# A change to a kernel

A Trainium2 kernel in Tile for eight cores. Each change is traced through the code before it is run; then its result is given, and at the end why.

## The inputs

From the reference program:

~~~python
kernel_name = 'mk_flamingo_gated_d1_seqx_r4_fad4f6'
~~~

The reference program's inputs, by name, type and shape, before any split over the cores:

~~~text
x: bfloat16 [8, 512, 256]
ctx_1024: bfloat16 [8, 512, 256]
g_xattn: bfloat16 [1]
g_ffn: bfloat16 [1]
L0_ffn_wq: bfloat16 [256, 256]
L0_ffn_wk: bfloat16 [256, 256]
L0_ffn_wv: bfloat16 [256, 256]
L0_ffn_wo: bfloat16 [256, 256]
L0_ffn_w_router: bfloat16 [256, 8]
L0_ffn_wg: bfloat16 [8, 256, 704]
L0_ffn_wu: bfloat16 [8, 256, 704]
L0_ffn_wd: bfloat16 [8, 704, 256]
L0_ffn_g1: bfloat16 [256]
L0_ffn_g2: bfloat16 [256]
~~~

## The kernel

This version passes the check below. Lines that stand in the diff are not repeated here, as marked.

~~~python
import numpy as np
import ml_dtypes
import concourse.bass as bass
from concourse import mybir
from concourse import dve_ops
F = mybir.ActivationFunctionType
A = mybir.AluOpType
AX = mybir.AxisListType
BF = mybir.dt.bfloat16
F32 = mybir.dt.float32
F16 = mybir.dt.float16
U32 = mybir.dt.uint32
I32 = mybir.dt.int32
ET = mybir.EngineType
C8 = ("core_a", "core_b", "hbm")
PSUM = bass.MemoryType.PSUM
BIG = 3.0e38
LO, HI = 1.0e-32, 1.0e33
HS = (0, 2, 1, 3, 4, 6)
WHY = "counts and offsets of 512 picks over 8 experts: 1..256 and 0..512 by construction"
def input_shard_spec():
    return {"x": (C8, None, None), "ctx_1024": (C8, None, None)}
def _consts():
    p = np.arange(128)
    ident = np.eye(128, dtype=np.float32)
    U = (p[:, None] < p[None, :]).astype(np.float32)
    ones = np.ones((128, 128), np.float32)
    inv = 1.0 / 10000.0 ** (np.arange(0, 16, 2, dtype=np.float32) / 16)
    t = np.arange(512, dtype=np.float32)
    fr = np.einsum("i,j->ij", t, inv).astype(np.float32)
    cos, sin = np.cos(fr), np.sin(fr)
    c16 = np.concatenate([cos, cos], -1).reshape(4, 128, 16).transpose(1, 0, 2).reshape(128, 64)
    s16 = np.concatenate([-sin, sin], -1).reshape(4, 128, 16).transpose(1, 0, 2).reshape(128, 64)
    cb = np.concatenate([U, ones, c16, s16], 1).astype(ml_dtypes.bfloat16)
    i8 = np.tile(np.arange(8, dtype=np.float32), (128, 1))
    mincnt = np.tile(np.repeat(np.array([1.0, 0.0], np.float32), 8), (128, 1))
    cf = np.concatenate([i8, mincnt], 1).astype(np.float32)
    i512 = np.tile(np.arange(512, dtype=np.float16), (128, 1))
    return ident.astype(ml_dtypes.bfloat16), cb, cf, i512
def bcast(ap, dims):
    return bass.AP(ap.tensor, ap.offset, [ap.ap[0]] + list(dims))
def kernel(tc, ins, outs):
    nc = tc.nc
    V, S, T, G, SY = nc.vector, nc.scalar, nc.tensor, nc.gpsimd, nc.sync
    out = outs[0]
    idn, cbn, cfn, ion = _consts()
    idd = nc.inline_tensor(idn, name="idd")
    cbd = nc.inline_tensor(cbn, name="cbd")
    cfd = nc.inline_tensor(cfn, name="cfd")
    iod = nc.inline_tensor(ion, name="iod")
    with tc.sbuf_pool(name="sb", bufs=1) as sb, \
            tc.sbuf_pool(name="wk", bufs=2) as wk, \
            tc.sbuf_pool(name="w1", bufs=1) as w1, \
            tc.sbuf_pool(name="pp", bufs=3) as pp, \
            tc.sbuf_pool(name="xep", bufs=2) as xep, \
            tc.tile_pool(name="pss", bufs=2, space=PSUM) as pss, \
            tc.tile_pool(name="pso", bufs=1, space=PSUM) as pso, \
            tc.tile_pool(name="psm", bufs=2, space=PSUM) as psm:
        x_sb = sb.tile([128, 4, 256], BF, name="x_sb")
        c_sb = sb.tile([128, 4, 256], BF, name="c_sb")
        big = sb.tile([128, 4, 4, 16, 32], BF, name="big", tag="big")
        cp, xn, qp, kp = (big[:, i] for i in range(4))
        ident_t = sb.tile([128, 128], BF, name="ident_t")
        cf = sb.tile([128, 24], F32, name="cf")
        cb = sb.tile([128, 384], BF, name="cb")
        iota = sb.tile([128, 512], F16, name="iota")
        gx = sb.tile([128, 2], BF, name="gx")
        xs = ins["x"][0].rearrange("(t p) d -> p t d", p=128)
        cs_ = ins["ctx_1024"][0].rearrange("(t p) d -> p t d", p=128)
        SY.dma_start(out=x_sb[:, 0:1], in_=xs[:, 0:1])
        S.dma_start(out=c_sb[:, 0:2], in_=cs_[:, 0:2])
        SY.dma_start(out=c_sb[:, 2:4], in_=cs_[:, 2:4])
        S.dma_start(out=ident_t[:], in_=idd[:])
        SY.dma_start(out=x_sb[:, 1:4], in_=xs[:, 1:4])
        ident = ident_t[:]
        warm = sb.tile([128, 1], F32, name="warm")
        mh = sb.tile([128, 1], F32, name="mh")
        V.memset(warm[:], 0.0)
        S.activation(warm[:], warm[:], F.Exp)
        G.memset(mh[:], -0.5)
        def rsqrt(o, v):
            G.tensor_tensor(o, v, bcast(mh[:], [(0, v.free_size())]), A.pow)
        def flat(a):
            return a.rearrange("p t h c -> p (t h) c")
        qzs = [sb.tile([128, 4, 4, 128], BF, name=f"qz{i}") for i in range(3)]
        def qz_zero(i):
            G.memset(qzs[i][:].rearrange("p a b c -> p (a b c)").bitcast(F32), 0.0)
        S.dma_start(out=gx[:, 0:1], in_=bass.AP(ins["g_xattn"], 0, [[0, 128], [1, 1]]))
        S.dma_start(out=gx[:, 1:2], in_=bass.AP(ins["g_ffn"], 0, [[0, 128], [1, 1]]))
        tg = sb.tile([128, 2], F32, name="tg")
        S.activation(tg[:], gx[:], F.Tanh)
        va1 = sb.tile([128, 4, 16, 17], BF, name="va1")
        va2 = sb.tile([128, 4, 16, 17], BF, name="va2")
        SY.dma_start(out=cb[:], in_=cbd[:])
        SY.dma_start(out=cf[:], in_=cfd[:])
        SY.dma_start(out=iota[:], in_=iod[:])
        Umat, ones = cb[:, 0:128], cb[:, 128:256]
        cosv = cb[:, 256:320].rearrange("p (t f) -> p t f", t=4)
        sinv = cb[:, 320:384].rearrange("p (t f) -> p t f", t=4)
        iota8, mincnt = cf[:, 0:8], cf[:, 8:24]
        g12b = sb.tile([128, 2, 2], BF, name="g12b")
        SY.dma_start(out=g12b[:, 0, :], in_=ins["L0_ffn_g1"].rearrange("(k p) -> p k", p=128))
        SY.dma_start(out=g12b[:, 1, :], in_=ins["L0_ffn_g2"].rearrange("(k p) -> p k", p=128))
        g2b = sb.tile([128, 256], BF, name="g2b")
        SY.dma_start(out=g2b[:], in_=bass.AP(ins["L0_ffn_g2"], 0, [[0, 128], [1, 256]]))
        wqkv = sb.tile([128, 2, 768], BF, name="wqkv")
        for i, n in enumerate(("wq", "wk", "wv")):
            SY.dma_start(out=wqkv[:, :, i * 256:(i + 1) * 256], in_=ins["L0_ffn_" + n].rearrange("(k p) n -> p k n", p=128))
        wo = sb.tile([128, 2, 256], BF, name="wo")
        SY.dma_start(out=wo[:], in_=ins["L0_ffn_wo"].rearrange("(k p) n -> p k n", p=128))
        wr = sb.tile([128, 2, 8], BF, name="wr")
        SY.dma_start(out=wr[:], in_=ins["L0_ffn_w_router"].rearrange("(k p) n -> p k n", p=128))
        wg = sb.tile([128, 8, 2, 768], BF, name="wg")
        wu = sb.tile([128, 8, 2, 768], BF, name="wu")
        wd = sb.tile([128, 8, 6, 256], BF, name="wd")
        for e0 in range(0, 8, 4):
            es = slice(e0, e0 + 4)
            SY.dma_start(out=wg[:, es, :, 0:704], in_=ins["L0_ffn_wg"][es].rearrange("e (k p) h -> p e k h", p=128))
            SY.dma_start(out=wu[:, es, :, 0:704], in_=ins["L0_ffn_wu"][es].rearrange("e (k p) h -> p e k h", p=128))
            for e in range(e0, e0 + 4):
                SY.dma_start(out=wd[:, e, 0:5, :], in_=ins["L0_ffn_wd"][e, 0:640].rearrange("(i p) d -> p i d", p=128))
            SY.dma_start(out=wd[0:64, es, 5, :], in_=ins["L0_ffn_wd"][es, 640:704].rearrange("e p d -> p e d"))
        kT = sb.tile([128, 4, 512], BF, name="kT")
        kT2 = sb.tile([128, 4, 512], BF, name="kT2")
        st0 = sb.tile([128, 4, 6], F32, name="st0")
        mv0 = sb.tile([128, 4, 2], F32, name="mv0")
        ve0 = sb.tile([128, 4], F32, name="ve0")
        rs0 = sb.tile([128, 4], F32, name="rs0")
        def ev(E, d, src):
            (S.copy if E is S else V.tensor_copy)(d, src)
        def pad_g(src, dst, g, E):
            ps = psm.tile([128, 4, 128], BF, name="tp", tag="m")
            for t in range(4):
                T.transpose(ps[:, t, :], src[:, t, g * 4:(g + 1) * 4, :].rearrange("p a b -> p (a b)"), ident)
            ev(E, dst[:, g, :], ps[:].rearrange("p t c -> p (t c)"))
        def pad_t(src, dst, t, E, g0=0, g1=4):
            ps = psm.tile([128, 4, 128], BF, name="tp", tag="m")
            for g in range(g0, g1):
                T.transpose(ps[:, g, :], src[:, t, g * 4:(g + 1) * 4, :].rearrange("p a b -> p (a b)"), ident)
            ev(E, dst[:, g0:g1, t * 128:(t + 1) * 128], ps[:, g0:g1])
        def pad_q(src, ph, g0=0, g1=4):
            dst = qzs[ph % 3]
            t = ph % 4
            ps = psm.tile([128, 4, 128], BF, name="tp", tag="m")
            for g in range(g0, g1):
                T.transpose(ps[:, g, :], src[:, t, g * 4:(g + 1) * 4, :].rearrange("p a b -> p (a b)"), ident)
            for j in range(4):
                r = slice(32 * j, 32 * j + 32)
                V.tensor_copy(dst[r, g0:g1, j, :], ps[r, g0:g1])
        def ln0(t):
            V.bn_stats(st0[:, t, :], x_sb[:, t, :])
            V.bn_aggr(mv0[:, t, :], st0[:, t, :])
            V.tensor_scalar(ve0[:, t:t + 1], mv0[:, t, 1:2], 1e-5, None, A.add)
            rsqrt(rs0[:, t:t + 1], ve0[:, t:t + 1])
            V.tensor_scalar(xn[:, t, :, 0:16], x_sb[:, t, :].rearrange("p (h d) -> p h d", d=16), mv0[:, t, 0:1], rs0[:, t:t + 1], A.subtract, A.mult)
        def heads(a):
            return a.rearrange("p (h d) -> p h d", d=16)
        pool_start = tc.manual_schedule(engines={ET.Pool, ET.DVE, ET.PE})
        pool_start.__enter__()
        G.memset(xn[:, 0, :, 16:32], 0.0)
        qz_zero(0)
        V.memset(flat(cp)[:, :, 16:32], 0.0)
        V.memset(flat(cp)[:, :, 16:19], 1.0)
        for t in (2, 3):
            S.copy(cp[:, t, :, 0:16], heads(c_sb[:, t, :]))
        V.bn_stats(st0[:, 0, :], x_sb[:, 0, :])
        V.bn_aggr(mv0[:, 0, :], st0[:, 0, :])
        V.tensor_scalar(ve0[:, 0:1], mv0[:, 0, 1:2], 1e-5, None, A.add)
        rsqrt(rs0[:, 0:1], ve0[:, 0:1])
        for t in (0, 1):
            V.tensor_copy(cp[:, t, :, 0:16], heads(c_sb[:, t, :]))
        pad_g(cp, kT, 0, S)
        pad_g(cp, kT, 1, S)
        V.tensor_scalar(xn[:, 0, :, 0:16], heads(x_sb[:, 0, :]), mv0[:, 0, 0:1], rs0[:, 0:1], A.subtract, A.mult)
        pad_q(xn, 0, 0, 1)
        V.memset(flat(xn)[:, 16:64, 16:32], 0.0)
        G.memset(va1[:, :, :, 16:17], 1.0)
        for t in range(4):
            G.tensor_copy(va1[:, t, :, 0:16], heads(c_sb[:, t, :]))
        g12 = sb.tile([128, 2, 2], F32, name="g12")
        tgh = sb.tile([128, 1], F32, name="tgh")
# ... lines 182 to 187 stand in the diff
            for t in range(1, 4):
                V.bn_stats(st0[:, t, :], x_sb[:, t, :])
                V.bn_aggr(mv0[:, t, :], st0[:, t, :])
            V.tensor_scalar(ve0[:, 1:4], mv0[:, 1:4, 1], 1e-5, None, A.add)
            rsqrt(rs0[:, 1:4], ve0[:, 1:4])
            for t in range(1, 4):
                V.tensor_scalar(xn[:, t, :, 0:16], heads(x_sb[:, t, :]), mv0[:, t, 0:1], rs0[:, t:t + 1], A.subtract, A.mult)
            qz_zero(2)
            G.tensor_copy(g12[:], g12b[:])
            for k in range(2):
                G.tensor_scalar(wqkv[:, k, :], wqkv[:, k, :], g12[:, 0, k:k + 1], None, A.mult)
                G.tensor_scalar(wr[:, k, :], wr[:, k, :], g12[:, 1, k:k + 1], None, A.mult)
            G.memset(flat(qp)[:, :, 16:32], 0.0)
            G.memset(flat(kp)[:, :, 16:32], 0.0)
            G.memset(flat(kp)[:, :, 16:19], 1.0)
            G.memset(flat(qp)[:, :, 16:17], -200.0)
# ... lines 204 to 209 stand in the diff
                for c, v in ((16, 1), (17, 512), (18, 2), (19, 0)):
                    G.memset(cnts[i][:, c:c + 1], v)
            G.memset(wg[:, :, :, 704:768], 0.0)
            G.memset(wu[:, :, :, 704:768], 0.0)
            G.memset(wd[64:128, :, 5, :], 0.0)
        x1 = sb.tile([128, 4, 256], F32, name="x1")
        x2 = sb.tile([128, 4, 256], F32, name="x2")
        base = sb.tile([128, 4, 256], F32, name="base")
        l1 = sb.tile([128, 4, 16], F32, name="l1")
        l2 = sb.tile([128, 4, 16], F32, name="l2")
        hr = sb.tile([128, 4, 256], BF, name="hr")
        mine = sb.tile([128, 4, 256], BF, name="mine")
        hhs, sss, mxs, mis = [], [], [], []
        for hf in range(2):
            hhs.append(sb.tile([128, 2, 256], F32, name=f"hh{hf}"))
            sss.append(sb.tile([128, 2], F32, name=f"ss{hf}"))
            mxs.append(sb.tile([128, 2, 8], F32, name=f"mx{hf}"))
            mis.append(sb.tile([128, 2, 8], U32, name=f"mi{hf}"))
        def steps(ph, kTs, va, oh):
            causal, t = divmod(ph, 4)
            nb = t + 1 if causal else 4
            qz = qzs[ph % 3]
            units = [(g, kt) for g in range(4) for kt in range(nb)]
            n_mm = 16 * nb
            cnt = [0]
            res = []
            for i in range(0, len(units), 2):
                box = {}
                def st(i=i, box=box):
                    ps = pss.tile([128, 2, 512], F32, name="s", tag="s")
                    box["s"] = ps
                    for u in range(2):
                        g, kt = units[i + u]
                        T.matmul(ps[:, u, :], kTs[:, g, kt * 128:(kt + 1) * 128], qz[:, g].rearrange("p j q -> p (j q)"), start=True, stop=True)
                def ex(i=i, box=box):
                    P = pp.tile([128, 2, 512], BF, name="P", tag="P")
                    box["p"] = P
                    S.activation(P[:], box["s"][:], F.Exp, scale=0.25)
                    for u in range(2):
                        if causal and units[i + u][1] == t:
                            v = bcast(P[:, u, 0:1], [(128, 4), (1, 128)])
                            G.affine_select(v, v, [[0, 4], [1, 128]], A.is_ge, 0.0, base=0, channel_multiplier=-1)
                def pv(i=i, box=box):
                    if "o" not in oh:
                        oh["o"] = pso.tile([128, 512], F32, name="o", tag="o")[:, 0:272].rearrange("p (h c) -> p h c", c=17)
                    o = oh["o"]
                    for u in range(2):
                        g, kt = units[i + u]
                        for j in range(4):
                            h = 4 * g + j
                            cnt[0] += 1
                            T.matmul(o[:, h, :], box["p"][:, u, j * 128:(j + 1) * 128], va[:, kt, h, :],
                                     start=cnt[0] == 1, stop=cnt[0] == n_mm)
# ... lines 263 to 273 stand in the diff
            vv = wk.tile([128, 2], F32, name="vv")
            rr = wk.tile([128, 2], F32, name="rr")
            V.bn_stats(st[:], x1[:, t, :])
            V.bn_aggr(mv[:], st[:])
# ... lines 278 to 329 stand in the diff
            aoT = wk.tile([128, 2, 128], BF, name="aoT")
            ev(E, aoT[:], tp[:])
            yield
# ... lines 333 to 361 stand in the diff
            V.tensor_scalar(ms[:], ss[:], 1.0 / 256, 1e-6, A.mult, A.add)
            r2 = wk.tile([128, 2], F32, name="r2")
            rsqrt(r2[:], ms[:])
            ix = wk.tile([128, 2, 2], F32, name="ix")
            V.tensor_copy(ix[:], mi[:, :, 0:2])
            cm = wk.tile([128, 2, 2, 2, 8], F32, name="cm")
            ixb = bcast(ix[:], [(2, 2), (1, 2), (0, 8)])
            i8b = bcast(iota8, [(0, 2), (0, 2), (1, 8)])
            V.tensor_tensor(cm[:, 0], i8b, ixb, A.is_equal)
            V.tensor_tensor(cm[:, 1], i8b, ixb, A.is_gt)
            mm = wk.tile([128, 2, 2, 8], BF, name="mm")
            V.tensor_tensor(mm[:], cm[:, :, :, 0, :], cm[:, :, :, 1, :], A.add)
            yield
            rp = psm.tile([128, 2, 2, 8], F32, name="rp", tag="m")
            T.matmul(rp[:, 1].rearrange("p a b -> p (a b)"), ones, mm[:, :, 0, :], start=True, stop=False)
            T.matmul(rp[:, 1].rearrange("p a b -> p (a b)"), ones, mm[:, :, 1, :], start=False, stop=True)
            for t in range(2):
                T.matmul(rp[:, 0, t, :], Umat, mm[:, 0, t, :], start=True, stop=False)
                T.matmul(rp[:, 0, t, :], ones, mm[:, 1, 0, :], start=False, stop=False)
# ... lines 381 to 435 stand in the diff
                G.tensor_scalar(base[:, tt, :], hhs[hf][:, t, :], tg[:, 1:2], None, A.mult)
                G.tensor_tensor(base[:, tt, :], base[:, tt, :], x1[:, tt, :], A.add)
        def hidden(hf):
            xe, eoT, cnt = xes[hf], eoTs[hf], cnts[hf]
            vals = {}
            for en, m0 in ((ET.PE, 0), (ET.DVE, 0), (ET.Activation, 0), (ET.Pool, 8)):
                _, v = nc.values_load_multi_w_load_instructions(cnt[0:1, m0:20], engines=[en], min_val=0, max_val=512,
                                                                skip_runtime_bounds_check_because=WHY)
                vals[en] = [None] * m0 + list(v)
            rP, rA, rD, rE = [], [], [], []
            for e in range(8):
                v = vals[ET.PE]
                r = T.shape_register(hf * 8 + e)
                T.move_shape([r], [[(v[16], v[e])]])
                rP.append(r)
                v = vals[ET.DVE]
                r = V.shape_register(hf * 8 + e)
                V.move_shape([r], [[(v[16], v[e]), (v[17], v[18])]])
                rD.append(r)
                r = V.shape_register(16 + hf * 8 + e)
                V.move_shape([r], [[(v[16], v[e])]])
                rE.append(r)
                v = vals[ET.Activation]
                r = S.shape_register(hf * 8 + e)
                S.move_shape([r], [[(v[16], v[e]), (v[17], v[18])]])
                rA.append(r)
            def xcopy(e):
                xE = xep.tile([128, 2, 256], BF, name="xE")
                if e == 0:
                    V.tensor_copy(xE[:], xe[:, :, bass.ds(vals[ET.DVE][8], 256)])
# ... lines 466 to 477 stand in the diff
                if e == 7:
# ... lines 479 to 543 stand in the diff
            st = steps(t, kT, va1, oh)
            st[-1][3].append(lambda t=t, oh=oh: active.append(x_post(t, oh["o"])))
            allst += st
# ... lines 547 to 559 stand in the diff
        pad_q(xn, 0, 1, 2)
        pad_q(xn, 0, 2, 4)
        pool_start.__exit__(None, None, None)
        with tc.manual_schedule(engines={ET.Pool}):
            pool_setup()
        n = len(allst)
        def advance():
# ... lines 567 to 579 stand in the diff
                    allst[i - 1][2]()
                advance()
# ... lines 582 to 607 stand in the diff
                mkbase(1)
                drain()
                active.append(combine(1))
                drain()
                send(1)
        for hf in range(2):
            for t in range(2):
                tt = hf * 2 + t
                (SY if t == 0 else S).dma_start(out=out[:, tt * 128:(tt + 1) * 128, :].rearrange("r p d -> p r d"), in_=everies[hf][:, :, t * 256:(t + 1) * 256])
~~~

## The check

Each version is built for the chip and then run in the instruction-level simulator with its race detector on. The run must end, and the outputs must be finite and agree with the reference within bounds. A version can fail by a data race, a semaphore race, a deadlock, NaN or inf, wrong values, a read of memory that it has not written, or a refusal by the build. The simulator fills memory that was never written with NaN and refuses most reads of bytes that still belong to an earlier tile. Tile gives a tile its slot at its first write; tiles of one tag take their slots in the order in which the code first writes them, while other ready work may be reordered; a deadlock over slots is found when the kernel is built.

## Change 1, to the kernel above

~~~diff
--- before.py
+++ after.py
@@ -182,6 +182,9 @@
         eEs = [sb.tile([128, 2, 256], BF, name=f"eE{i}") for i in range(2)]
         xes = [sb.tile([128, 2, 768], BF, name=f"xe{i}") for i in range(2)]
         eoTs = [sb.tile([128, 2, 768], BF, name=f"eoT{i}") for i in range(2)]
+        ntg = sb.tile([128, 1], F32, name="ntg")
+        sk = sb.tile([128, 2, 2, 512], BF, name="sk")
+        sel = sb.tile([128, 2, 512], BF, name="sel")
         cnts = [sb.tile([1, 20], I32, name=f"cnt{i}") for i in range(2)]
         def pool_setup():
             qz_zero(1)
@@ -204,6 +207,7 @@
             G.memset(qp[0:32, 0, :, 16:17], -40.0)
             G.memset(va2[:, :, :, 16:17], 1.0)
             G.tensor_scalar(tgh[:], tg[:, 1:2], 0.5, None, A.mult)
+            G.tensor_scalar(ntg[:], tg[:, 1:2], -0.5, None, A.mult)
             for i in range(2):
                 G.memset(eEs[i][:], 0.0)
                 G.memset(xes[i][:, :, 512:768], 0.0)
@@ -263,11 +267,11 @@
                 res.append([st, ex, pv, [], []])
             return res
         def x_post(t, o):
+            tight = t >= 2
             rc = l1[:, t, :]
             pr = wk.tile([128, 16, 16], F32, name="pr")
-            with tc.high_priority():
-                V.reciprocal(rc, o[:, :, 16])
-                V.tensor_tensor(pr[:], o[:, :, 0:16], bcast(rc, [(1, 16), (0, 16)]), A.mult)
+            V.reciprocal(rc, o[:, :, 16])
+            V.tensor_tensor(pr[:], o[:, :, 0:16], bcast(rc, [(1, 16), (0, 16)]), A.mult)
             V.scalar_tensor_tensor(x1[:, t, :], pr[:].rearrange("p a b -> p (a b)"), tg[:, 0:1], x_sb[:, t, :], A.mult, A.add)
             st = wk.tile([128, 6], F32, name="st")
             mv = wk.tile([128, 2], F32, name="mv")
@@ -278,52 +282,68 @@
             V.tensor_scalar(vv[:, 0:1], mv[:, 1:2], 1.0 + 1e-6, 1e-11, A.mult, A.add)
             V.tensor_scalar(vv[:, 1:2], mv[:, 1:2], 1e-5, None, A.add)
             rsqrt(rr[:], vv[:])
+            yield
+            yield
+            if not tight:
+                yield
             xr = wk.tile([128, 256], BF, name="xr")
             V.tensor_scalar(xr[:], x1[:, t, :], mv[:, 0:1], rr[:, 0:1], A.subtract, A.mult)
-            for _ in range((5, 5, 4, 3)[t]):
-                yield
+            yield
             tp = psm.tile([128, 2, 128], BF, name="tp2", tag="m")
             for k in range(2):
                 T.transpose(tp[:, k, :], xr[:, k * 128:(k + 1) * 128], ident)
+            if not tight:
+                yield
             xrT = wk.tile([128, 2, 128], BF, name="xrT")
             V.tensor_copy(xrT[:], tp[:])
             yield
+            pv = psm.tile([128, 256], F32, name="pv", tag="m")
+            for k in range(2):
+                T.matmul(pv[:], xrT[:, k, :], wqkv[:, k, 512:768], start=k == 0, stop=k == 1)
             pq = psm.tile([128, 512], F32, name="pq", tag="m")
             for i in range(2):
                 for k in range(2):
                     T.matmul(pq[:, i * 256:(i + 1) * 256], xrT[:, k, :], wqkv[:, k, i * 256:(i + 1) * 256], start=i + k == 0, stop=i + k == 2)
             yield
-            pv = psm.tile([128, 256], F32, name="pv", tag="m")
-            for k in range(2):
-                T.matmul(pv[:], xrT[:, k, :], wqkv[:, k, 512:768], start=k == 0, stop=k == 1)
             pq3 = pq[:].rearrange("p (h f) -> p h f", f=16)
             t1 = w1.tile([128, 32, 16], BF, name="t1")
             t2 = w1.tile([128, 32, 16], BF, name="t2")
             c = cosv[:, t, :]
             s0, s1 = sinv[:, t, 0:8], sinv[:, t, 8:16]
+            V.tensor_copy(va2[:, t, :, 0:16], heads(pv[:]))
             V.tensor_tensor(t1[:], pq3, bcast(c, [(0, 32), (1, 16)]), A.mult)
+            if not tight:
+                yield
             V.tensor_tensor(t2[:, :, 0:8], pq3[:, :, 8:16], bcast(s0, [(0, 32), (1, 8)]), A.mult)
             V.tensor_tensor(t2[:, :, 8:16], pq3[:, :, 0:8], bcast(s1, [(0, 32), (1, 8)]), A.mult)
+            yield
+            V.tensor_tensor(qp[:, t, :, 0:16], t1[:, 0:16, :], t2[:, 0:16, :], A.add)
             V.tensor_tensor(kp[:, t, :, 0:16], t1[:, 16:32, :], t2[:, 16:32, :], A.add)
-            V.tensor_tensor(qp[:, t, :, 0:16], t1[:, 0:16, :], t2[:, 0:16, :], A.add)
-            V.tensor_copy(va2[:, t, :, 0:16], heads(pv[:]))
-            for _ in range((4, 4, 2, 2)[t]):
-                yield
+            G.tensor_scalar(x2[:, t, :], x1[:, t, :], mv[:, 0:1], rr[:, 1:2], A.subtract, A.mult)
+            yield
+            if t == 3:
+                pad_q(qp, 4 + t)
+            else:
+                ps = psm.tile([128, 4, 128], BF, name="tp", tag="m")
+                for g in range(4):
+                    T.transpose(ps[:, g, :], qp[:, t, g * 4:(g + 1) * 4, :].rearrange("p a b -> p (a b)"), ident)
+                qc = wk.tile([128, 4, 128], BF, name="qc")
+                V.tensor_copy(qc[:], ps[:])
+                for j in range(4):
+                    r = slice(32 * j, 32 * j + 32)
+                    SY.dma_start(out=qzs[(4 + t) % 3][r, :, j, :], in_=qc[r])
+            yield
             pad_t(kp, kT2, t, V)
-            yield
-            pad_q(qp, 4 + t)
-            G.tensor_scalar(x2[:, t, :], x1[:, t, :], mv[:, 0:1], rr[:, 1:2], A.subtract, A.mult)
         def s_post(tt, o):
             hf, t = divmod(tt, 2)
-            E = S if tt == 3 else V
+            lastt = tt == 3
+            E = S if lastt else V
             hh, ss = hhs[hf], sss[hf]
             rc = l2[:, tt, :]
             ao = wk.tile([128, 256], BF, name="ao")
-            with tc.high_priority():
-                V.reciprocal(rc, o[:, :, 16])
-                V.tensor_tensor(heads(ao[:]), o[:, :, 0:16], bcast(rc, [(1, 16), (0, 16)]), A.mult)
-            for _ in range(3):
-                yield
+            V.reciprocal(rc, o[:, :, 16])
+            V.tensor_tensor(heads(ao[:]), o[:, :, 0:16], bcast(rc, [(1, 16), (0, 16)]), A.mult)
+            yield
             tp = psm.tile([128, 2, 128], BF, name="tp3", tag="m")
             for k in range(2):
                 T.transpose(tp[:, k, :], ao[:, k * 128:(k + 1) * 128], ident)
@@ -333,29 +353,34 @@
             ph = psm.tile([128, 256], F32, name="ph", tag="m")
             for k in range(2):
                 T.matmul(ph[:], aoT[:, k, :], wo[:, k, :], start=k == 0, stop=k == 1)
+            if lastt:
+                yield
             hb = wk.tile([128, 256], BF, name="hb")
-            if tt == 3:
+            if lastt:
                 V.tensor_tensor(hb[:], ph[:], x2[:, tt, :], A.add)
             V.tensor_tensor(hh[:, t, :], ph[:], x2[:, tt, :], A.add)
-            if tt < 3:
+            if not lastt:
                 G.tensor_copy(hb[:], hh[:, t, :])
-            yield
+                yield
             yield
             tp = psm.tile([128, 2, 128], BF, name="tp4", tag="m")
             for k in range(2):
                 T.transpose(tp[:, k, :], hb[:, k * 128:(k + 1) * 128], ident)
+            sq = w1.tile([128, 256], F32, name="sq")
+            if lastt:
+                S.activation(sq[:], hh[:, t, :], F.Square, accum_out=ss[:, t:t + 1])
+                yield
+            else:
+                V.tensor_tensor_reduce(sq[:], hh[:, t, :], hh[:, t, :], 1.0, 0.0, A.mult, A.add, ss[:, t:t + 1])
             hbT = wk.tile([128, 2, 128], BF, name="hbT")
             ev(E, hbT[:], tp[:])
             yield
             lp = psm.tile([128, 8], F32, name="lp", tag="m")
             for k in range(2):
                 T.matmul(lp[:], hbT[:, k, :], wr[:, k, :], start=k == 0, stop=k == 1)
+            if lastt:
+                yield
             V.max_with_indices(mxs[hf][:, t, :], mis[hf][:, t, :], lp[:])
-            sq = w1.tile([128, 256], F32, name="sq")
-            if tt == 3:
-                S.activation(sq[:], hh[:, t, :], F.Square, accum_out=ss[:, t:t + 1])
-            else:
-                V.tensor_tensor_reduce(sq[:], hh[:, t, :], hh[:, t, :], 1.0, 0.0, A.mult, A.add, ss[:, t:t + 1])
         def route(hf):
             hh, ss, mx, mi = hhs[hf], sss[hf], mxs[hf], mis[hf]
             ms = wk.tile([128, 2], F32, name="ms")
@@ -381,55 +406,59 @@
                 T.matmul(rp[:, 0, t, :], ones, mm[:, 1, 1, :], start=False, stop=t == 0)
                 if t == 1:
                     T.matmul(rp[:, 0, t, :], ones, mm[:, 0, 0, :], start=False, stop=True)
+            yield
             V.tensor_tensor(cnts[hf][:, 0:16], rp[0:1, 1].rearrange("p a b -> p (a b)"), mincnt[0:1, :], A.max)
             pm = wk.tile([128, 2, 2, 8], F32, name="pm")
             V.tensor_tensor(pm[:], bcast(rp[:, 0], [(8, 2), (0, 2), (1, 8)]), cm[:, 0], A.mult)
             pos = wk.tile([128, 2, 2], F32, name="pos")
             V.tensor_reduce(pos[:], pm[:], AX.X, A.add)
-            sel = w1.tile([128, 2, 512], BF, name="sel")
-            s0 = w1.tile([128, 2, 512], BF, name="s0")
-            for t in range(2):
-                V.tensor_scalar(s0[:, t, :], iota[:], pos[:, t, 0:1], None, A.is_equal)
-                V.scalar_tensor_tensor(sel[:, t, :], iota[:], pos[:, t, 1:2], s0[:, t, :], A.is_equal, A.add)
-            for t in range(2):
-                tt = hf * 2 + t
-                V.scalar_tensor_tensor(hr[:, tt, :], hh[:, t, :], r2[:, t:t + 1], g2b[:], A.mult, A.mult)
-            xe = xes[hf]
-            for _ in range(3):
-                yield
-            for dk in range(2):
-                xp = psm.tile([128, 512], F32, name="xp", tag="m")
-                for c in range(2):
-                    for t in range(2):
-                        T.matmul(xp[:, c * 256:(c + 1) * 256], hr[:, hf * 2 + t, dk * 128:(dk + 1) * 128], sel[:, t, c * 256:(c + 1) * 256],
-                                 start=c + t == 0, stop=c + t == 2)
-                    yield
-                if dk == 0 or hf == 0:
-                    V.tensor_copy(xe[:, dk, 0:512], xp[:])
-                else:
-                    S.copy(xe[:, dk, 0:512], xp[:])
             df = wk.tile([128, 2], F32, name="df")
             V.tensor_tensor(df[:], mx[:, :, 0], mx[:, :, 1], A.subtract)
             V.tensor_tensor(df[:], df[:], r2[:], A.mult)
             th = wk.tile([128, 2], F32, name="th")
             S.activation(th[:], df[:], F.Tanh, scale=0.5)
-            w12 = wk.tile([128, 2, 2], F32, name="w12")
-            G.tensor_scalar(w12[:, 0, :], th[:], 1.0, tgh[:], A.add, A.mult)
-            G.tensor_scalar(w12[:, 1, :], th[:], -1.0, 1.0, A.mult, A.add)
-            G.tensor_scalar(w12[:, 1, :], w12[:, 1, :], tgh[:], None, A.mult)
+            wb = wk.tile([128, 2, 2], BF, name="wb")
+            G.tensor_scalar(wb[:, 0, :], th[:], 1.0, tgh[:], A.add, A.mult)
+            G.tensor_scalar(wb[:, 1, :], th[:], ntg[:], tgh[:], A.mult, A.add)
+            for t in range(2):
+                for k in range(2):
+                    V.tensor_scalar(sk[:, k, t, :], iota[:], pos[:, t, k:k + 1], None, A.is_equal)
+            yield
+            for t in range(2):
+                tt = hf * 2 + t
+                V.scalar_tensor_tensor(hr[:, tt, :], hh[:, t, :], r2[:, t:t + 1], g2b[:], A.mult, A.mult)
+            for t in range(2):
+                V.tensor_tensor(sel[:, t, :], sk[:, 0, t, :], sk[:, 1, t, :], A.add)
+            yield
+            yield
+            xe = xes[hf]
+            for dk in range(2):
+                xp = psm.tile([128, 512], F32, name="xp", tag="m")
+                for t in range(2):
+                    T.matmul(xp[:], hr[:, hf * 2 + t, dk * 128:(dk + 1) * 128], sel[:, t, :], start=t == 0, stop=t == 1)
+                yield
+                ev(V if dk == 0 else S, xe[:, dk, 0:512], xp[:])
+            rt[hf] = (wb,)
+        def route_w(hf):
+            (wb,) = rt[hf]
+            wp = psm.tile([128, 4], F32, name="wp", tag="m")
+            n = 0
+            for c in range(4):
+                for t in range(2):
+                    for k in range(2):
+                        T.matmul(wp[:, c:c + 1], sk[:, k, t, c * 128:(c + 1) * 128], wb[:, k, t:t + 1], start=n == 0, stop=n == 15)
+                        n += 1
+            yield
+            ws = wk.tile([128, 4], F32, name="ws")
+            V.tensor_copy(ws[:], wp[:])
             swT = wk.tile([128, 4, 256], BF, name="swT")
             for t in range(2):
-                sw = w1.tile([128, 512], BF, name="sw")
-                sv = w1.tile([128, 512], BF, name="sv")
-                V.tensor_scalar(sw[:], iota[:], pos[:, t, 0:1], w12[:, 0, t:t + 1], A.is_equal, A.mult)
-                V.tensor_scalar(sv[:], iota[:], pos[:, t, 1:2], w12[:, 1, t:t + 1], A.is_equal, A.mult)
-                V.tensor_tensor(sw[:], sw[:], sv[:], A.add)
-                yield
                 tp = psm.tile([128, 4, 128], BF, name="tp5", tag="m")
                 for c in range(4):
-                    T.transpose(tp[:, c, :], sw[:, c * 128:(c + 1) * 128], ident)
-                V.tensor_copy(swT[:, :, t * 128:(t + 1) * 128], tp[:])
-            rt[hf] = swT
+                    T.transpose(tp[:, c, :], sel[:, t, c * 128:(c + 1) * 128], ident)
+                yield
+                ev(S if hf == 0 else V, swT[:, :, t * 128:(t + 1) * 128], tp[:])
+            rt[hf] = (ws, swT)
         def mkbase(hf):
             for t in range(2):
                 tt = hf * 2 + t
@@ -466,12 +495,30 @@
                 else:
                     S.copy(xE[:], xe[:, :, bass.ds(vals[ET.Activation][8 + e], 256)])
                 return xE
+            def gu_mm(e, ip, xE):
+                gu = pss.tile([128, 2, 2, 256], F32, name="gu", tag="s")
+                for a, w in enumerate((wg, wu)):
+                    for i in range(2):
+                        for k in range(2):
+                            c = (ip * 2 + i) * 128
+                            T.matmul(gu[:, i, a, :].shape_from_register(rP[e]), w[:, e, k, c:c + 128],
+                                     xE[:, k, :].shape_from_register(rP[e]), start=k == 0, stop=k == 1)
+                sl = wk.tile([128, 3, 256], BF, name="sl")
+                sp = bcast(sl[:], [(512, 2), (1, 256)])
+                S.activation(sp.shape_from_register(rA[e]), gu[:, :, 0].shape_from_register(rA[e]), F.Silu)
+                return gu, sp
+            def mul(e, ip, hT, gu, sp):
+                h_ = bcast(hT[:, HS[2 * ip]], [(512, 2), (1, 256)])
+                V.custom_op(dve_ops.TENSOR_MUL_SAT, out=h_.shape_from_register(rD[e]),
+                            in0=gu[:, :, 1].shape_from_register(rD[e]), in1=sp.shape_from_register(rD[e]), s0=BIG, s1=-BIG)
             def down(e, hT):
                 dp = psm.tile([128, 2, 256], F32, name="dp", tag="m")
                 for dk in range(2):
                     for i in range(6):
                         T.matmul(dp[:, dk, :].shape_from_register(rP[e]), wd[:, e, i, dk * 128:(dk + 1) * 128],
                                  hT[:, HS[i], :].shape_from_register(rP[e]), start=i == 0, stop=i == 5)
+                return dp
+            def down_ev(e, dp):
                 eE = eEs[e % 2]
                 for dk in range(2):
                     V.tensor_copy(eE[:, dk].shape_from_register(rE[e]), dp[:, dk].shape_from_register(rE[e]))
@@ -479,65 +526,68 @@
                     V.tensor_copy(eoT[:, :, bass.ds(vals[ET.DVE][8 + e], 256)], eE[:])
                 else:
                     G.tensor_copy(eoT[:, :, bass.ds(vals[ET.Pool][8 + e], 256)], eE[:])
-            it = 0
-            nxt = xcopy(0)
-            prev = None
-            for e in range(8):
-                xE = nxt
-                if e < 7:
-                    nxt = xcopy(e + 1)
-                hT = wk.tile([128, 7, 256], BF, name="hT")
-                for ip in range(3):
-                    gu = pss.tile([128, 2, 2, 256], F32, name="gu", tag="s")
-                    for a, w in enumerate((wg, wu)):
-                        for i in range(2):
-                            for k in range(2):
-                                c = (ip * 2 + i) * 128
-                                T.matmul(gu[:, i, a, :].shape_from_register(rP[e]), w[:, e, k, c:c + 128],
-                                         xE[:, k, :].shape_from_register(rP[e]), start=k == 0, stop=k == 1)
-                    sl = wk.tile([128, 3, 256], BF, name="sl")
-                    sp = bcast(sl[:], [(512, 2), (1, 256)])
-                    h_ = bcast(hT[:, HS[2 * ip]], [(512, 2), (1, 256)])
-                    S.activation(sp.shape_from_register(rA[e]), gu[:, :, 0].shape_from_register(rA[e]), F.Silu)
-                    V.custom_op(dve_ops.TENSOR_MUL_SAT, out=h_.shape_from_register(rD[e]),
-                                in0=gu[:, :, 1].shape_from_register(rD[e]), in1=sp.shape_from_register(rD[e]), s0=BIG, s1=-BIG)
-                    if ip == 1 and prev is not None:
-                        down(*prev)
-                        prev = None
+            units = [(e, ip) for e in range(8) for ip in range(3)]
+            xE = {0: xcopy(0)}
+            hT, pend, dps = {}, {}, {}
+            for u in range(24 + 3):
+                if u < 24:
+                    e, ip = units[u]
+                    if ip == 0:
+                        hT[e] = wk.tile([128, 7, 256], BF, name="hT")
+                    pend[u] = gu_mm(e, ip, xE[e])
+                    if ip == 1 and e < 7:
+                        xE[e + 1] = xcopy(e + 1)
+                if u >= 1 and u - 1 in pend:
+                    e, ip = units[u - 1]
+                    mul(e, ip, hT[e], *pend.pop(u - 1))
+                if u >= 4 and (u - 4) % 3 == 0:
+                    dps[(u - 4) // 3] = down((u - 4) // 3, hT[(u - 4) // 3])
+                if u >= 5 and (u - 5) % 3 == 0:
+                    e = (u - 5) // 3
+                    down_ev(e, dps[e])
+                if u == 25:
+                    dps[7] = down(7, hT[7]) if 7 not in dps else dps[7]
+                if u < 26:
                     yield
-                prev = (e, hT)
-            down(*prev)
-            yield
+            if 7 in dps and units:
+                pass
         def combine(hf):
-            swT = rt[hf]
+            ws, swT = rt[hf]
             eoT = eoTs[hf]
-            ep = psm.tile([128, 4, 256], BF, name="ep", tag="m")
             eo = w1.tile([128, 4, 256], BF, name="eo")
             for cc in range(2):
-                for c in range(2 * cc, 2 * cc + 2):
+                ep = psm.tile([128, 2, 256], BF, name="ep", tag="m")
+                for c in range(2):
                     for dk in range(2):
-                        T.transpose(ep[:, c, dk * 128:(dk + 1) * 128], eoT[:, dk, c * 128:(c + 1) * 128], ident)
-                if cc == 0:
-                    V.tensor_copy(eo[:, 0:2], ep[:, 0:2])
-                else:
-                    S.copy(eo[:, 2:4], ep[:, 2:4])
-                yield
-            yield
+                        T.transpose(ep[:, c, dk * 128:(dk + 1) * 128], eoT[:, dk, (cc * 2 + c) * 128:(cc * 2 + c + 1) * 128], ident)
+                if hf == 0:
+                    yield
+                for c in range(2):
+                    ch = cc * 2 + c
+                    if cc == 0:
+                        V.tensor_scalar(eo[:, ch, :], ep[:, c, :], ws[:, ch:ch + 1], None, A.mult)
+                    else:
+                        S.mul(eo[:, ch, :], ep[:, c, :], ws[:, ch:ch + 1])
+            if hf == 0:
+                yield
             for t in range(2):
                 tt = hf * 2 + t
                 y = psm.tile([128, 256], F32, name="y", tag="m")
                 for c in range(4):
                     T.matmul(y[:], swT[:, c, t * 128:(t + 1) * 128], eo[:, c, :], start=c == 0, stop=c == 3)
+                if hf == 0:
+                    yield
                 V.tensor_tensor(mine[:, tt, :], y[:], base[:, tt, :], A.add)
-                yield
         rt = {}
         active = []
-        last = []
         def drain():
             while active:
                 for gen in list(active):
                     if next(gen, active) is active:
                         active.remove(gen)
+        def after(*gens):
+            for gen in gens:
+                yield from gen
         allst = []
         for t in range(4):
             oh = {}
@@ -547,13 +597,12 @@
         for t in range(4):
             oh = {}
             st = steps(4 + t, kT2, va2, oh)
-            st[-1][3].append(lambda t=t, oh=oh: active.append(s_post(t, oh["o"])) if t < 3 else last.append(s_post(3, oh["o"])))
+            st[-1][3].append(lambda t=t, oh=oh: active.append(after(s_post(1, oh["o"]), route(0)) if t == 1 else s_post(t, oh["o"])))
             allst += st
         for i, g in ((0, 2), (1, 3)):
             allst[i][4].append(lambda g=g: pad_g(cp, kT, g, V))
         for i, t in ((2, 1), (6, 2), (9, 3)):
             allst[i][4].append(lambda t=t: pad_q(xn, t))
-        allst[-8][3].append(lambda: active.append(route(0)))
         with tc.high_priority():
             allst[0][0]()
             allst[1][0]()
@@ -567,13 +616,13 @@
             for gen in list(active):
                 if next(gen, active) is active:
                     active.remove(gen)
-        with tc.manual_schedule(engines={ET.PE}):
+        MAN = {ET.PE, ET.DVE, ET.Activation, ET.Pool}
+        with tc.manual_schedule(engines=MAN):
             for i in range(n + 1):
                 if i < n:
-                    with tc.high_priority():
-                        allst[i][1]()
-                        if i + 2 < n:
-                            allst[i + 2][0]()
+                    allst[i][1]()
+                    if i + 2 < n:
+                        allst[i + 2][0]()
                     for f in allst[i][4]:
                         f()
                 if i > 0:
@@ -582,26 +631,24 @@
                 if i > 0:
                     for f in allst[i - 1][3]:
                         f()
-        def after(*gens):
-            for gen in gens:
-                yield from gen
-        with tc.manual_schedule(engines={ET.PE}):
-            active.append(after(last[0], route(1)))
-            for _ in range(2):
-                advance()
+            chain = active.pop()
+            drain()
+            active.append(after(chain, route(1)))
+            advance()
             active.append(hidden(0))
+            active.append(route_w(0))
             drain()
+            mkbase(0)
         every2 = sb.tile([128, 2, 8, 512], BF, name="every", tag="big")
         everies = [every2[:, i] for i in range(2)]
         with tc.collective(replica_groups=[list(range(8))], shared_outs=[every2[:]], sems=2) as cc:
             def send(hf):
                 cc.remote_dma_broadcast_einops(everies[hf], mine[:, 2 * hf:2 * hf + 2].rearrange("p t d -> p (t d)"), remote_sem=cc.sems[hf], repeat="R p f -> S p R f")
                 cc.wait_inc(cc.sems[hf], 16, acquire=[everies[hf]])
-            with tc.manual_schedule(engines={ET.PE}):
-                mkbase(0)
+            with tc.manual_schedule(engines=MAN):
                 active.append(hidden(1))
                 advance()
-                active.append(combine(0))
+                active.append(after(combine(0), route_w(1)))
                 for _ in range(8):
                     advance()
                 send(0)
~~~

### Trace

1. The hunks in order.
 - Setup: adds `ntg`, `sk` (4096 B), `sel` (2048 B) in `sb`, and one Pool op writing `ntg`.
 - `x_post`: drops `tc.high_priority()`, moves the yields, holds `pv` and `pq` (PSUM tag "m") over a yield; for t<3 q goes through `qc` and four DMAs to `qzs`.
 - `s_post`: drops `high_priority`, new yields, `sq` moved.
 - `route` builds `sk`, `sel`, `wb`; `route_w` is new (`wp`, `tp5`, `ws`, `swT`).
 - `hidden`: split into `gu_mm`, `mul`, `down`, `down_ev`. `combine`: `ep` per half, scaled by `ws`.
 - Scheduling: `route(0)` follows `s_post(1)`; the main loop's manual schedule grows from `{ET.PE}` to `MAN = {PE, DVE, Activation, Pool}`; the tail is reordered.

2. Space. Per partition: `sb` totals about 168256 B (weights 73728, `big` 16384, `qzs` 12288, `x1`+`x2`+`base` 12288, `xes`+`eoTs` 12288, `kT`+`kT2` 8192, `sk`+`sel` 6144, `hhs` 4096, `x_sb`+`c_sb` 4096, `hr`+`mine` 4096, `va1`+`va2` 4352, `wqkv` 3072, `eEs` 2048, the rest 5184 or so). `wk` is 13120 × 2 = 26240, `w1` 5120, `pp` 6144, `xep` 2048. The sum is near 207808 B. The Trainium skill puts the usable space at about 208 KiB = 212992 B. It fits with about 5 KiB left. PSUM: pss 2 × 2 banks, pso 1, psm 2, in all 7 of 8.

3. New operands. `G.tensor_scalar(ntg[:], tg[:, 1:2], -0.5, ...)` touches SBUF only. `wb` is made on Pool from `th`, `ntg`, `tgh`, all fp32 in SBUF; both scalars were written in `pool_setup`. `S.mul(eo, ep, ws)` reads PSUM on ScalarE with a [128,1] scale. `V.tensor_scalar(sk...)` compares against the fp32 `pos`. Nothing illegal shows.

4. Loop numbers. Phases 0 to 3 have nb=4, so 16 units and 8 steps each: indices 0..31. Phases 4 to 7 have 2, 4, 6, 8 steps: 32..33, 34..37, 38..43, 44..51; n=52. Each trip i issues `ex(i)`, `st(i+2)`, the extra functions, then `allst[i - 1][2]()` (the PV matmuls of i-1), then `advance()`, then the appends of index i-1. So `x_post(t)` is appended in trip 8(t+1), and its k-th `next` is in trip 8(t+1)+k.

5. Are the `qzs` overwrites safe? `x_post(0)` writes `qzs[1]` in trip 19; phase 1's last `st` (15) was issued in trip 13. `x_post(1)` writes `qzs[2]` in trip 27, after `st(23)` in trip 21. `x_post(2)` writes `qzs[0]` in trip 32, after `st(31)` in trip 29. `x_post(3)` writes `qzs[1]` in trip 40, after `st(33)` in trip 31; its `pad_t` in trip 41 precedes `st(44)` in trip 42. Data arrives before its readers in code order, and Tile adds the waits, the DMAs included.

6. Does the single "o" slot (`pso`, bufs=1) still turn over? A phase's first `pv` allocates a new "o", which needs the old tile's readers, `V.reciprocal(rc, o[:, :, 16])` and the multiply, to finish. Those come one line later, in `advance()` of the same trip. Before, `high_priority` and a freely scheduled DVE let them go ahead. Now DVE's order is the code's order, so whatever earlier generators put on DVE in that trip comes first.
 - Trip 9: only `x_post(0)` is active; its reciprocal follows nothing that needs a later PE instruction.
 - Trip 17: `x_post(0)` is at next 9, the `t2` products, which read `pq` from trip 15. No cycle.
 - Trip 25: `x_post(1)` is likewise at next 9. No cycle.

7. Trip 33. `x_post(2)` is tight. Its nexts: 1 statistics, 2 empty, 3 `xr`, 4 `tp`/`xrT`, 5 `pv`,`pq`, 6 `va2`,`t1`,`t2`, 7 `qp`,`kp`, 8 the `qc` path, 9 `pad_t(kp, kT2, t, V)`. It began in trip 25, so trip 33 is next 9. PE order: step 32's PV matmuls, which first write phase 4's "o", then `pad_t`'s transposes. DVE order: `pad_t`'s `V.tensor_copy`, then `x_post(3)`'s reciprocal of phase 3's "o". The matmul waits for the slot, hence for that reciprocal; the reciprocal stands behind the copy on DVE; the copy waits for transposes that stand behind the matmul on PE. That closes a cycle.

8. Is "m" (bufs=2) also hit? In trip 37 `x_post(3)`, first in `active`, is at next 5 and takes both slots with `pv` and `pq`, then yields. `s_post(0)`, appended in trip 34, is at next 3 in trip 37: `T.matmul(ph[:], ...)` needs a slot, so `pv` must be released by `V.tensor_copy(va2[:, t, :, 0:16], heads(pv[:]))` in trip 38. On DVE `V.tensor_tensor(hh[:, t, :], ph[:], ...)` of trip 37 stands before that copy and waits for `ph`. A second, independent cycle.

9. Trip 39: step 38's PV matmuls want "o" from `s_post(1)`'s first next, while `s_post(0)` (next 5) places `tp4` transposes and the `hbT` copy before it in the queues. The shape of step 7 again.

10. The tail. `chain = active.pop()` takes `s_post(3)`, appended last in trip 52; `drain()` finishes `route(0)`, so `rt[0]` exists for `route_w(0)`. `sk` and `sel` are single, but `route_w(0)` needs four nexts while the chain is still in `s_post(3)`, so `route(1)`'s rewrite is later in code order. `eE` rows and the `hidden` unit indices run out at u=25 with `down(7)` from (25-4)%3==0 and `down_ev` at u=26. No fault here.

11. Forecast. Values, operands and space look sound. The deciding point is the order now fixed on DVE together with PE: the "o" slot cycle in trip 33 is the first, the "m" cycle in trip 37 another. Neither depends on timing if manual order means code order on each named engine. The build is expected to report a deadlock over slots.

Verdict before the run: it deadlocks (chance of passing: 17 in 100).

### Result

The version deadlocked.

~~~text
concourse.bass_interp.DeadlockException: Deadlock detected!
Tile every_2189 (needed by I-2191, InstRemoteDMABroadcastHostgenTriggerAnt from kernel.py::644) is waiting for a slot of tag 'big' of pool 'sb' (bufs=1); all of that tag's slots are held by big_120.
Tile o_946 (needed by I-947, InstMatmult from kernel.py::265) is waiting for a slot of tag 'o' (without tag= or offset=, a tile's tag is its name) of pool 'pso' (bufs=1); all of that tag's slots are held by o_767.
Tile P_988 (needed by I-989, InstActivation from kernel.py::251) is waiting for a slot of tag 'P' (without tag= or offset=, a tile's tag is its name) of pool 'pp' (bufs=3); all of that tag's slots are held by P_913, P_939, P_974.
If the tiles on a line above must be live at the same time, raise bufs= for their tag or give some of them another tag.
Core 0, ins I-948, InstMatmult from kernel.py::265 deadlocked waiting for instruction I-947, InstMatmult from kernel.py::265 to start in instruction I-948
Core 0, ins I-949, InstMatmult from kernel.py::265 deadlocked waiting for instruction I-948, InstMatmult from kernel.py::265 to start in instruction I-949
Core 0, ins I-951, InstMatmult from kernel.py::265 deadlocked waiting for instruction I-950, InstMatmult from kernels/tile_own_a
~~~

## Trying a fix

Step 7 found it: o_946 (I-947) is phase 4's, o_767 phase 3's; P_988 and every_2189 wait behind. The message's end is cut. Running the newest generator first puts its reciprocal before older DVE work (also step 9), and `ph` before `pv` and `pq` (step 8).

~~~diff
--- before.py
+++ after.py
@@ -593,10 +593,10 @@
             oh = {}
             st = steps(t, kT, va1, oh)
-            st[-1][3].append(lambda t=t, oh=oh: active.append(x_post(t, oh["o"])))
+            st[-1][3].append(lambda t=t, oh=oh: active.insert(0, x_post(t, oh["o"])))
             allst += st
         for t in range(4):
             oh = {}
             st = steps(4 + t, kT2, va2, oh)
-            st[-1][3].append(lambda t=t, oh=oh: active.append(after(s_post(1, oh["o"]), route(0)) if t == 1 else s_post(t, oh["o"])))
+            st[-1][3].append(lambda t=t, oh=oh: active.insert(0, after(s_post(1, oh["o"]), route(0)) if t == 1 else s_post(t, oh["o"])))
             allst += st
         for i, g in ((0, 2), (1, 3)):
@@ -632,5 +632,5 @@
                     for f in allst[i - 1][3]:
                         f()
-            chain = active.pop()
+            chain = active.pop(0)
             drain()
             active.append(after(chain, route(1)))
~~~

In trip 33 phase 3's reciprocal now precedes `pad_t`'s copy on DVE. In trip 37 `ph` is taken and read before `pv` and `pq` take both slots. Recounted through both tail blocks, at most two "m" tiles are live in code order, also with `dp` held over a yield. `pop(0)` still yields `s_post(3)`. No space is added. The remaining risk is a value fault or race that the deadlock hid. Chance of passing: 84 in 100.

The patched version passed the check.

The run confirms that the build completes and the outputs agree; the patched version was not run on a chip. The patch cures the fault for the check. It gives up no part of the change, only the oldest-first order within a trip. One `next` on each post at its append would also free "o" in time, but step 8 would need its own mend. The hunks were run only together, so the "m" cure is not proven alone. At the `pop` the list `active` holds only `s_post(3)`, since `s_post(2)` ended in trip 50 and `route(0)` in trip 51, so `pop()` and `pop(0)` take the same generator.

## Why change 1 failed

The deciding rule is that a queue kept in code order holds back everything behind a waiting instruction. With one "o" slot, whatever stands on DVE before the old tile's last readers must not need a PE instruction behind the matmul that waits for the slot. The order comes from `MAN`. Before the change only PE was manual, and the reciprocal stood under `tc.high_priority()`, so DVE could run it first.

On a chip. The build stops while the instructions are being ordered, so no program exists and nothing reaches a chip.

The trace in hindsight. Step 7 decided it, and step 6 had named the rule. One clause of step 10 is false: `drain()` does not finish `route(0)`. The generator that joins `s_post(1)` and `route(0)` has its first `next` in trip 39 and ends with its thirteenth in trip 51, so `rt[0]` is already set and that `drain()` finds nothing to run. The step's conclusion that `rt[0]` exists still holds.

Step 8's "m" cycle and step 9's shape in trip 39 also hold against the code. No run showed either one, since the first build reported the block in trip 33. The patched version keeps two "m" slots and meets both trips with the newest generator first, which removes both cycles.

Step 2's list adds to 207808 B, and its rest of 5184 B recounts exactly when each tile is padded to a multiple of 32 B.

To carry over. When a change puts the queues of several engines in code order, check each turnover of a tile slot, whatever its pool and number of buffers. Nothing that stands ahead of the old tile's last uses in their queues may wait, directly or through another engine, for an instruction that stands behind the new tile's first write.
